# A change to a kernel

A Trainium2 kernel in Tile for eight cores. Each change is traced through the code before it is run; then its result is given, and at the end why.

## The inputs

From the reference program:

~~~python
kernel_name = 'mk_flamingo_gated_d1_seqx_r8_65a035'
~~~

The reference program's inputs, by name, type and shape, before any split over the cores:

~~~text
x: bfloat16 [4, 512, 128]
ctx_1024: bfloat16 [4, 77, 128]
g_xattn: bfloat16 [1]
g_ffn: bfloat16 [1]
L0_xattn_Wq: bfloat16 [128, 128]
L0_xattn_Wkv: bfloat16 [256, 128]
L0_xattn_Wout: bfloat16 [128, 128]
L0_xattn_bout: bfloat16 [128]
L0_ffn_Wg: bfloat16 [128, 8]
L0_ffn_W1: bfloat16 [8, 128, 512]
L0_ffn_b1: bfloat16 [8, 512]
L0_ffn_W2: bfloat16 [8, 512, 128]
L0_ffn_b2: bfloat16 [8, 128]
~~~

## The kernel

This version passes the check below. Lines that stand in the diff are not repeated here, as marked.

~~~python
# ... lines 1 to 5 stand in the diff
    get_dma_mask_from_physical,
    logical_to_physical_core_id,
)
BF16 = mybir.dt.bfloat16
F32 = mybir.dt.float32
# ... lines 11 to 30 stand in the diff
    ctx = ins["ctx_1024"]
    Wq, Wkv, Wout, bout = (ins["L0_xattn_" + k] for k in ("Wq", "Wkv", "Wout", "bout"))
# ... lines 33 to 310 stand in the diff
~~~

## The check

Each version is built for the chip and then run in the instruction-level simulator with its race detector on. The run must end, and the outputs must be finite and agree with the reference within bounds. A version can fail by a data race, a semaphore race, a deadlock, NaN or inf, wrong values, a read of memory that it has not written, or a refusal by the build. The simulator fills memory that was never written with NaN and refuses most reads of bytes that still belong to an earlier tile. Tile gives a tile its slot at its first write; tiles of one tag take their slots in the order in which the code first writes them, while other ready work may be reordered; a deadlock over slots is found when the kernel is built.

## Change 1, to the kernel above

~~~diff
--- before.py
+++ after.py
@@ -1,5 +1,4 @@
 import concourse.bass as bass
-import concourse.tile as tile
 from concourse import mybir
 from concourse.libnrt import (
     PhysicalAddress,
@@ -11,20 +10,17 @@
 AF = mybir.ActivationFunctionType
 ALU = mybir.AluOpType
 AX = mybir.AxisListType
+ET = mybir.EngineType
 KEYS = 77
-NH = 16
-HD = 8
 CH = 103
 NE = 8
 EPS = 1e-5
-SCALE = HD ** -0.5
+SCALE = 8 ** -0.5
 def input_shard_spec():
     return {
         "x": (("core_a", "core_b"), "hbm", None),
         "ctx_1024": (("core_a", "core_b"), None, None),
     }
-def bcast(ap, n):
-    return ap.partition_broadcast(n)
 def kernel(tc, ins, outs):
     nc = tc.nc
     x = ins["x"]
@@ -33,278 +29,351 @@
     Wg, W1, b1, W2, b2 = (ins["L0_ffn_" + k] for k in ("Wg", "W1", "b1", "W2", "b2"))
     out = outs[0]
     from contextlib import ExitStack
-    es = ExitStack()
-    with es:
+    with ExitStack() as es:
         cp = es.enter_context(tc.tile_pool(name="const", bufs=1))
         wp = es.enter_context(tc.tile_pool(name="work", bufs=2))
-        pS = es.enter_context(tc.tile_pool(name="pS", bufs=4, space=bass.MemoryType.PSUM))
+        hp = es.enter_context(tc.tile_pool(name="hp", bufs=4))
+        pS = es.enter_context(tc.tile_pool(name="pS", bufs=6, space=bass.MemoryType.PSUM))
         pM = es.enter_context(tc.tile_pool(name="pM", bufs=2, space=bass.MemoryType.PSUM))
-        pY = es.enter_context(tc.tile_pool(name="pY", bufs=2, space=bass.MemoryType.PSUM))
-        def C(shape, dt, name):
-            return cp.tile(shape, dt, name=name)
-        nc.scalar.preload_act_table_set("natural_log_exp_and_others")
-        x_sb = C([128, 2, 128], BF16, "x_sb")
-        nc.sync.dma_start(out=x_sb[:], in_=x[0].rearrange("(p j) d -> p j d", j=2))
-        ctx_sb = C([KEYS, 128], BF16, "ctx_sb")
-        nc.scalar.dma_start(out=ctx_sb[:], in_=ctx[0])
-        wkv_sb = C([128, 2, 128], BF16, "wkv_sb")
-        nc.sync.dma_start(out=wkv_sb[:], in_=Wkv[:, :].rearrange("(s p) i -> p s i", p=128))
-        wq_sb = C([128, 128], BF16, "wq_sb")
-        nc.scalar.dma_start(out=wq_sb[:], in_=Wq[:, :])
-        wo_sb = C([128, 128], BF16, "wo_sb")
-        nc.sync.dma_start(out=wo_sb[:], in_=Wout[:, :])
-        w1_sb = C([128, NE, 512], BF16, "w1_sb")
-        w1b_sb = C([128, NE, 512], BF16, "w1b_sb")
-        w1p = C([128, NE, 512], BF16, "w1p")
-        w2_sb = C([128, NE, 512], BF16, "w2_sb")
-        w1v = W1[:, :, :].rearrange("e d f -> d e f")
-        for a in range(0, NE, 4):
-            nc.sync.dma_start(out=w1_sb[:, a:a + 4], in_=w1v[:, a:a + 4])
-            nc.sync.dma_start(
-                out=w1b_sb[:, a:a + 4],
-                in_=W1[a:a + 4, 127, :].partition_broadcast(128))
-        nc.sync.dma_start(out=w1p[127:128, :, :], in_=b1[:, :].unsqueeze(0))
-        w2v = W2[:, :, :].rearrange("e (p c) d -> p e (c d)", c=4)
-        for a in range(0, NE, 4):
-            nc.sync.dma_start(out=w2_sb[:, a:a + 4], in_=w2v[:, a:a + 4])
-        gx = C([128, 2], BF16, "gx")
-        nc.gpsimd.dma_start(out=gx[:, 0:1], in_=ins["g_xattn"][:].partition_broadcast(128))
-        nc.gpsimd.dma_start(out=gx[:, 1:2], in_=ins["g_ffn"][:].partition_broadcast(128))
-        bo_sb = C([128, 128], BF16, "bo_sb")
-        nc.gpsimd.dma_start(out=bo_sb[:], in_=bout[:].partition_broadcast(128))
-        wg_sb = C([128, NE], BF16, "wg_sb")
-        wgb_sb = C([128, NE], BF16, "wgb_sb")
-        nc.gpsimd.dma_start(out=wg_sb[:], in_=Wg[:, :])
-        nc.gpsimd.dma_start(out=wgb_sb[:], in_=Wg[127, :].partition_broadcast(128))
-        b2p = C([128, 128], BF16, "b2p")
-        nc.vector.memset(b2p[:], 0.0)
-        nc.gpsimd.dma_start(out=b2p[0:NE, :], in_=b2[:, :])
-        ident = C([128, 128], BF16, "ident")
-        nc.gpsimd.memset(ident[:], 1.0)
-        nc.gpsimd.affine_select(out=ident[:], in_=ident[:], compare_op=ALU.is_equal, fill=0.0,
-                                base=0, pattern=[[-1, 128]], channel_multiplier=1)
-        mask4 = C([128, 4, 4], BF16, "mask4")
-        nc.gpsimd.memset(mask4[:], 1.0)
-        nc.gpsimd.affine_select(out=mask4[:], in_=mask4[:], compare_op=ALU.is_ge, fill=0.0,
-                                base=0, pattern=[[-32, 4], [-8, 4]], channel_multiplier=1)
-        nc.gpsimd.affine_select(out=mask4[:], in_=mask4[:], compare_op=ALU.is_ge, fill=0.0,
-                                base=7, pattern=[[32, 4], [8, 4]], channel_multiplier=-1)
-        mk = C([128, 4], F32, "mk")
-        nc.vector.tensor_reduce(out=mk[:], in_=mask4[:].rearrange("p q h -> p h q"), op=ALU.add, axis=AX.X)
-        mrow = C([CH, 3, 4], F32, "mrow")
-        nc.gpsimd.memset(mrow[:], 1.0)
-        nc.gpsimd.affine_select(out=mrow[:], in_=mrow[:], compare_op=ALU.is_ge, fill=0.0,
-                                base=0, pattern=[[CH, 3], [-KEYS, 4]], channel_multiplier=1)
-        nc.gpsimd.affine_select(out=mrow[:], in_=mrow[:], compare_op=ALU.is_ge, fill=0.0,
-                                base=KEYS - 1, pattern=[[-CH, 3], [KEYS, 4]], channel_multiplier=-1)
-        selT = C([128, 3 * CH], BF16, "selT")
-        sel4 = C([32, 3 * CH], BF16, "sel4")
-        for q in range(4):
-            sl = selT[32 * q:32 * q + 32, :]
-            nc.gpsimd.memset(sl, 1.0)
-            nc.gpsimd.affine_select(out=sl, in_=sl, compare_op=ALU.is_ge, fill=0.0,
-                                    base=0, pattern=[[1, 3 * CH]], channel_multiplier=-KEYS)
-            nc.gpsimd.affine_select(out=sl, in_=sl, compare_op=ALU.is_ge, fill=0.0,
-                                    base=KEYS - 1, pattern=[[-1, 3 * CH]], channel_multiplier=KEYS)
-        nmp = C([128, 2, 4, 32], BF16, "nmp")
-        nc.gpsimd.memset(nmp[:], 0.0)
-        cpad = C([128, 2, 128], BF16, "cpad")
-        nc.gpsimd.memset(cpad[:], 0.0)
-        xn2 = C([128, 2, 128], BF16, "xn2")
-        nc.gpsimd.memset(xn2[:, :, 127:128], 1.0)
-        eps_t = C([128, 1], F32, "eps_t")
-        nc.vector.memset(eps_t[:], EPS)
-        kmT = C([128, 3 * CH], BF16, "kmT")
-        nc.vector.memset(kmT[:, 308:309], 0.0)
-        ctr = C([128, 3 * CH], BF16, "ctr")
-        nc.vector.memset(ctr[:, 308:309], 0.0)
-        vm = C([CH, 3, 4, 4, 9], BF16, "vm")
-        nc.vector.tensor_copy(out=vm[:, :, :, :, 8], in_=mrow[:].unsqueeze(3).to_broadcast([CH, 3, 4, 4]))
-        tg = C([128, 2], F32, "tg")
-        nc.scalar.activation(out=tg[:], in_=gx[:], func=AF.Exp, scale=2.0)
-        nc.vector.tensor_scalar(tg[:], tg[:], 1.0, None, ALU.add)
-        nc.vector.reciprocal(tg[:], tg[:])
-        nc.vector.tensor_scalar(tg[:], tg[:], -2.0, 1.0, ALU.mult, ALU.add)
-        def layernorm_stats(src_ap, mv, j):
-            st = wp.tile([128, 6], F32, name="st")
-            nc.vector.bn_stats(out=st[:], in_=src_ap)
-            nc.vector.bn_aggr(out=mv[:, j, :], in_=st[:])
-        mv1 = C([128, 2, 2], F32, "mv1")
-        for j in range(2):
-            layernorm_stats(x_sb[:, j, :], mv1, j)
-        rs1 = C([128, 2], F32, "rs1")
-        nc.scalar.activation(out=rs1[:], in_=mv1[:, :, 1], func=AF.Ln, bias=eps_t[:])
-        nc.scalar.activation(out=rs1[:], in_=rs1[:], func=AF.Exp, scale=-0.5)
-        xn1 = C([128, 2, 128], BF16, "xn1")
-        for j in range(2):
-            nc.vector.tensor_scalar(xn1[:, j, :], x_sb[:, j, :], mv1[:, j, 0:1], rs1[:, j:j + 1],
-                                    ALU.subtract, ALU.mult)
-        def T(src, parts, ptile):
-            nc.tensor.transpose(ptile, src, ident[0:parts, 0:parts])
-        pt = pM.tile([128, KEYS], BF16, name="m")
-        T(ctx_sb[:], KEYS, pt[:])
-        nc.vector.tensor_copy(out=ctr[:, 0:308].rearrange("p (h k) -> p h k", h=4),
-                              in_=pt[:].unsqueeze(1).to_broadcast([128, 4, KEYS]))
-        pw = pM.tile([128, 4, 128], BF16, name="m")
-        T(wkv_sb[:, 0, :], 128, pw[:, 0, :])
-        T(wkv_sb[:, 1, :], 128, pw[:, 1, :])
-        T(wq_sb[:], 128, pw[:, 2, :])
-        T(wo_sb[:], 128, pw[:, 3, :])
-        wT = C([128, 4, 128], BF16, "wT")
-        nc.scalar.copy(out=wT[:, 0, :], in_=pw[:, 0, :])
-        nc.scalar.copy(out=wT[:, 1, :].rearrange("p (h q d) -> p q h d", h=4, q=4),
-                       in_=pw[:, 1, :].rearrange("p (q h d) -> p q h d", h=4, q=4))
-        nc.scalar.copy(out=wT[:, 2:4, :], in_=pw[:, 2:4, :])
-        pk = pM.tile([128, KEYS], F32, name="m")
-        nc.tensor.matmul(pk[:], lhsT=wT[:, 0, :], rhs=ctr[:, 0:KEYS], start=True, stop=True)
-        nc.vector.tensor_tensor(out=kmT[:, 0:308].rearrange("p (h k) -> p h k", h=4),
-                                in0=pk[:].unsqueeze(1).to_broadcast([128, 4, KEYS]),
-                                in1=mk[:].unsqueeze(2).to_broadcast([128, 4, KEYS]), op=ALU.mult)
-        px = pM.tile([128, 2, 128], BF16, name="m")
-        for j in range(2):
-            T(xn1[:, j, :], 128, px[:, j, :])
-        xnT = C([128, 256], BF16, "xnT")
-        nc.scalar.copy(out=xnT[:], in_=px[:].rearrange("p j t -> p (j t)"))
-        pq = pM.tile([128, 256], F32, name="m")
-        nc.tensor.matmul(pq[:], lhsT=wT[:, 2, :], rhs=xnT[:], start=True, stop=True)
-        qT = C([128, 256], BF16, "qT")
-        nc.scalar.copy(out=qT[:], in_=pq[:])
-        pv = pM.tile([CH, 3, 128], F32, name="m")
+        gath = nc.dram_tensor("gath_rows", [2, 8, 128, 128], BF16)
+        with tc.manual_schedule(engines={ET.PE, ET.Activation, ET.DVE, ET.Pool, ET.SP}):
+            body(tc, nc, x, ctx, Wq, Wkv, Wout, bout, Wg, W1, b1, W2, b2, ins, out, cp, wp, hp, pS, pM, gath)
+def body(tc, nc, x, ctx, Wq, Wkv, Wout, bout, Wg, W1, b1, W2, b2, ins, out, cp, wp, hp, pS, pM, gath):
+    act, dve, pool, pe, sp = nc.scalar, nc.vector, nc.gpsimd, nc.tensor, nc.sync
+    def C(shape, dt, name):
+        return cp.tile(shape, dt, name=name)
+    x_sb = C([128, 2, 128], BF16, "x_sb")
+    ctx_sb = C([KEYS, 128], BF16, "ctx_sb")
+    wk_sb = C([128, 128], BF16, "wk_sb")
+    wv_sb = C([128, 128], BF16, "wv_sb")
+    wq_sb = C([128, 128], BF16, "wq_sb")
+    wo_sb = C([128, 128], BF16, "wo_sb")
+    w1_sb = C([128, NE, 512], BF16, "w1_sb")
+    w1b_sb = C([128, NE, 512], BF16, "w1b_sb")
+    w1p = C([128, NE, 512], BF16, "w1p")
+    w2_sb = C([128, NE, 512], BF16, "w2_sb")
+    gx = C([128, 2], BF16, "gx")
+    bo_sb = C([1, 128], BF16, "bo_sb")
+    wg_sb = C([128, NE], BF16, "wg_sb")
+    wgb_sb = C([128, NE], BF16, "wgb_sb")
+    b2_sb = C([NE, 128], BF16, "b2_sb")
+    w1v = W1[:, :, :].rearrange("e d f -> d e f")
+    w2v = W2[:, :, :].rearrange("e (p c) d -> p e (c d)", c=4)
+    act.dma_start(out=wk_sb[:], in_=Wkv[0:128, :])
+    act.dma_start(out=wq_sb[:], in_=Wq[:, :])
+    act.preload_act_table_set("natural_log_exp_and_others")
+    sp.dma_start(out=x_sb[:, 0, :], in_=x[0, 0:128, :])
+    sp.dma_start(out=ctx_sb[:], in_=ctx[0])
+    sp.dma_start(out=x_sb[:, 1, :], in_=x[0, 128:256, :])
+    pool.dma_start(out=wv_sb[:], in_=Wkv[128:256, :])
+    def w1_load(a, b):
+        sp.dma_start(out=w1_sb[:, a:b], in_=w1v[:, a:b])
+    def w1b_load(a, b):
+        sp.dma_start(out=w1b_sb[:, a:b], in_=W1[a:b, 127, :].partition_broadcast(128))
+    def w2_load(a, b):
+        sp.dma_start(out=w2_sb[:, a:b], in_=w2v[:, a:b])
+    w1_load(0, 2)
+    sp.dma_start(out=gx[:, 0:1], in_=ins["g_xattn"][:].partition_broadcast(128))
+    sp.dma_start(out=gx[:, 1:2], in_=ins["g_ffn"][:].partition_broadcast(128))
+    w1b_load(0, 4)
+    w1_load(2, 4)
+    sp.dma_start(out=w1p[127:128, :, :], in_=b1[:, :].unsqueeze(0))
+    sp.dma_start(out=wg_sb[:], in_=Wg[:, :])
+    w2_load(0, 2)
+    w1_load(4, 8)
+    w1b_load(4, 8)
+    w2_load(2, 5)
+    w2_load(5, 8)
+    ident = C([128, 128], BF16, "ident")
+    pool.memset(ident[:], 1.0)
+    pool.affine_select(out=ident[:], in_=ident[:], compare_op=ALU.is_equal, fill=0.0,
+                       base=0, pattern=[[-1, 128]], channel_multiplier=1)
+    pool.dma_start(out=wo_sb[:], in_=Wout[:, :])
+    mrow = C([CH, 3, 4], F32, "mrow")
+    pool.memset(mrow[:], 1.0)
+    pool.affine_select(out=mrow[:], in_=mrow[:], compare_op=ALU.is_ge, fill=0.0,
+                       base=0, pattern=[[CH, 3], [-KEYS, 4]], channel_multiplier=1)
+    pool.affine_select(out=mrow[:], in_=mrow[:], compare_op=ALU.is_ge, fill=0.0,
+                       base=KEYS - 1, pattern=[[-CH, 3], [KEYS, 4]], channel_multiplier=-1)
+    pool.dma_start(out=bo_sb[:], in_=bout[:].unsqueeze(0))
+    pool.dma_start(out=wgb_sb[:], in_=Wg[127, :].partition_broadcast(128))
+    pool.dma_start(out=b2_sb[:], in_=b2[:, :])
+    nmp = C([128, 2, 4, 32], BF16, "nmp")
+    dve.memset(nmp[:], 0.0)
+    xn2 = C([128, 2, 128], BF16, "xn2")
+    dve.memset(xn2[:, :, 127:128], 1.0)
+    ones1 = C([1, 128], BF16, "ones1")
+    dve.memset(ones1[:], 1.0)
+    kmT = C([128, 3 * CH], BF16, "kmT")
+    dve.memset(kmT[:, 308:309], 0.0)
+    ctr = C([128, 3 * CH], BF16, "ctr")
+    dve.memset(ctr[:, 308:309], 0.0)
+    selT = C([128, 3 * CH], BF16, "selT")
+    dve.memset(selT[:, 308:309], 0.0)
+    idv = ident[:].rearrange("p (q h d) -> p h q d", q=4, h=4)
+    mk = C([128, 4], F32, "mk")
+    dve.tensor_reduce(out=mk[:], in_=idv, op=ALU.add, axis=AX.XY)
+    sm4 = C([128, 4], F32, "sm4")
+    dve.tensor_reduce(out=sm4[:], in_=ident[:].rearrange("p (q z) -> p z q", q=4)[:, 0:4, :],
+                      op=ALU.add, axis=AX.X)
+    dve.tensor_copy(out=selT[:, 0:308].rearrange("p (h k) -> p h k", h=4),
+                    in_=sm4[:].unsqueeze(2).to_broadcast([128, 4, KEYS]))
+    vm = C([CH, 3, 4, 4, 9], BF16, "vm")
+    dve.tensor_copy(out=vm[:, :, :, :, 8], in_=mrow[:].unsqueeze(3).to_broadcast([CH, 3, 4, 4]))
+    def T(src, parts, dst):
+        pe.transpose(dst, src, ident[0:parts, 0:parts])
+    def ln(src, dst, n, name):
+        st = wp.tile([128, 6], F32, name="st")
+        dve.bn_stats(out=st[:], in_=src)
+        mv = wp.tile([128, 2], F32, name="mv")
+        dve.bn_aggr(out=mv[:], in_=st[:])
+        rs = wp.tile([128, 1], F32, name="rs")
+        pool.tensor_scalar(rs[:], mv[:, 1:2], EPS, -0.5, ALU.add, ALU.pow)
+        dve.tensor_scalar(dst, src[:, 0:n], mv[:, 0:1], rs[:], ALU.subtract, ALU.mult)
+    xn1 = C([128, 2, 128], BF16, "xn1")
+    wT = C([128, 4, 128], BF16, "wT")
+    xnT = C([128, 2, 128], BF16, "xnT")
+    qT = C([128, 2, 128], BF16, "qT")
+    pk0 = pM.tile([128, 128], BF16, name="m")
+    T(wk_sb[:], 128, pk0[:])
+    act.copy(out=wT[:, 0, :], in_=pk0[:])
+    pq0 = pS.tile([128, 128], BF16, name="s")
+    T(wq_sb[:], 128, pq0[:])
+    act.copy(out=wT[:, 2, :], in_=pq0[:])
+    pt = pS.tile([128, KEYS], BF16, name="s")
+    T(ctx_sb[:], KEYS, pt[:])
+    ln(x_sb[:, 0, :], xn1[:, 0, :], 128, "a")
+    dve.tensor_copy(out=ctr[:, 0:308].rearrange("p (h k) -> p h k", h=4),
+                    in_=pt[:].unsqueeze(1).to_broadcast([128, 4, KEYS]))
+    pk = pM.tile([128, KEYS], F32, name="m")
+    pe.matmul(pk[:], lhsT=wT[:, 0, :], rhs=ctr[:, 0:KEYS], start=True, stop=True)
+    px = pS.tile([128, 128], BF16, name="s")
+    T(xn1[:, 0, :], 128, px[:])
+    act.copy(out=xnT[:, 0, :], in_=px[:])
+    pq = pS.tile([128, 128], F32, name="s")
+    pe.matmul(pq[:], lhsT=wT[:, 2, :], rhs=xnT[:, 0, :], start=True, stop=True)
+    dve.tensor_tensor(out=kmT[:, 0:308].rearrange("p (h k) -> p h k", h=4),
+                      in0=pk[:].unsqueeze(1).to_broadcast([128, 4, KEYS]),
+                      in1=mk[:].unsqueeze(2).to_broadcast([128, 4, KEYS]), op=ALU.mult)
+    act.copy(out=qT[:, 0, :], in_=pq[:])
+    pv0 = pM.tile([128, 128], BF16, name="m")
+    T(wv_sb[:], 128, pv0[:])
+    act.copy(out=wT[:, 1, :].rearrange("p (h q d) -> p q h d", h=4, q=4),
+             in_=pv0[:].rearrange("p (q h d) -> p q h d", h=4, q=4))
+    ln(x_sb[:, 1, :], xn1[:, 1, :], 128, "a")
+    tg = C([128, 2], F32, "tg")
+    tge = C([128, 2], F32, "tge")
+    x1 = C([128, 2, 128], F32, "x1")
+    xn2T = C([128, 2, 128], BF16, "xn2T")
+    cgate = C([128, 2, NE], F32, "cgate")
+    cb = C([128, 2, NE], BF16, "cb")
+    acc = C([128, 2, 128], F32, "acc")
+    out_t = [C([128, 128], BF16, f"out_t{j}") for j in range(2)]
+    wgp = C([128, NE], BF16, "wgp")
+    nmT = C([128, 2, 128], BF16, "nmT")
+    prs = {}
+    pms = {}
+    pos = {}
+    def R(q):
+        return slice(32 * q, 32 * q + 32)
+    def score(j, q):
+        pm = pS.tile([128, 512], F32, name="s")
+        pe.matmul(pm[:, 0:308], lhsT=qT[R(q), j, :], rhs=kmT[R(q), 0:308], start=True, stop=True)
+        pms[j, q] = pm
+    def rmax(j, q):
+        dve.tensor_reduce(out=nmp[:, j, q, 0:4],
+                          in_=pms[j, q][:, 0:308].rearrange("p (h k) -> p h k", h=4),
+                          op=ALU.max, axis=AX.X, negate=True)
+    def maxT(j, h):
+        pn = pM.tile([128, 128], BF16, name="m")
+        sl = slice(64 * h, 64 * h + 64)
+        T(nmp[:, j, 2 * h:2 * h + 2, :].rearrange("p q z -> p (q z)"), 128, pn[sl, :])
+        act.copy(out=nmT[sl, j, :], in_=pn[sl, :])
+    def scoreT(j, h):
+        ps = {}
+        for q in (2 * h, 2 * h + 1):
+            ps[q] = pS.tile([128, 512], F32, name="s")
         for c in range(3):
-            nc.tensor.matmul(pv[:, c, :], lhsT=ctr[:, c * CH:(c + 1) * CH], rhs=wT[:, 1, :],
-                             start=True, stop=True)
-        nc.vector.tensor_tensor(
-            out=vm[:].rearrange("p c h q n -> p (c h) q n")[:, :, :, 0:8],
-            in0=pv[:].rearrange("p c (h q d) -> p (c h) q d", h=4, q=4),
-            in1=mrow[:].rearrange("p c h -> p (c h)").unsqueeze(2).unsqueeze(3).to_broadcast([CH, 12, 4, 8]),
-            op=ALU.mult)
-        xb = C([128, 2, 128], F32, "xb")
-        tgb = C([128, 128], F32, "tgb")
-        nc.gpsimd.tensor_scalar(tgb[:], bo_sb[:], tg[:, 0:1], None, ALU.mult)
-        for j in range(2):
-            nc.gpsimd.tensor_tensor(out=xb[:, j, :], in0=tgb[:], in1=x_sb[:, j, :], op=ALU.add)
-        wgp = C([128, NE], BF16, "wgp")
-        nc.gpsimd.tensor_tensor(out=wgp[:], in0=wg_sb[:], in1=wgb_sb[:], op=ALU.subtract)
-        for e in range(NE):
-            nc.gpsimd.tensor_tensor(out=w1p[0:127, e, :], in0=w1_sb[0:127, e, :],
-                                    in1=w1b_sb[0:127, e, :], op=ALU.subtract)
-        x1 = C([128, 2, 128], F32, "x1")
-        mv2 = C([128, 2, 2], F32, "mv2")
-        rs2 = C([128, 2], F32, "rs2")
-        xn2T = C([128, 2, 128], BF16, "xn2T")
-        cgate = C([128, 2, NE], F32, "cgate")
-        acc = C([128, 2, 128], F32, "acc")
-        out_t = C([128, 2, 128], BF16, "out_t")
-        for j in range(2):
-            qs = qT[:, j * 128:(j + 1) * 128]
-            for q in range(4):
-                r = slice(32 * q, 32 * q + 32)
-                pm = pS.tile([128, 512], F32, name="s")
-                nc.tensor.matmul(pm[:, 0:308], lhsT=qs[r], rhs=kmT[r, 0:308], start=True, stop=True)
-                nc.vector.tensor_reduce(out=nmp[:, j, q, 0:4],
-                                        in_=pm[:, 0:308].rearrange("p (h k) -> p h k", h=4),
-                                        op=ALU.max, axis=AX.X, negate=True)
-            pn = pM.tile([128, 128], BF16, name="m")
-            T(nmp[:, j].rearrange("p q h -> p (q h)"), 128, pn[:])
-            nmT = wp.tile([128, 128], BF16, name="nmT")
-            nc.scalar.copy(out=nmT[:], in_=pn[:])
-            po = pM.tile([128, 4, 4, 9], F32, name="m")
-            for q in range(4):
-                r = slice(32 * q, 32 * q + 32)
-                ps = pS.tile([128, 512], F32, name="s")
-                for c in range(3):
-                    o = ps[0:CH, c * 128:(c + 1) * 128]
-                    nc.tensor.matmul(o, lhsT=kmT[r, c * CH:(c + 1) * CH], rhs=qs[r],
-                                     start=True, stop=False)
-                    nc.tensor.matmul(o, lhsT=selT[r, c * CH:(c + 1) * CH], rhs=nmT[r],
-                                     start=False, stop=True)
-                pr = wp.tile([CH, 384], BF16, name="pr")
-                nc.scalar.activation(out=pr[:], in_=ps[0:CH, 0:384], func=AF.Exp, scale=SCALE)
-                for c in range(3):
-                    nc.tensor.matmul(po[:, q], lhsT=pr[:, c * 128:(c + 1) * 128], rhs=vm[:, c, :, q, :],
-                                     start=(c == 0), stop=(c == 2))
-            rd = wp.tile([128, 16], F32, name="rd")
-            pov = po[:].rearrange("p q h n -> p (q h) n")
-            nc.vector.reciprocal(rd[:], pov[:, :, 8])
-            on = wp.tile([128, 16, 8], BF16, name="on")
-            nc.vector.tensor_tensor(out=on[:], in0=pov[:, :, 0:8],
-                                    in1=rd[:].unsqueeze(2).to_broadcast([128, 16, 8]), op=ALU.mult)
-            pn = pM.tile([128, 128], BF16, name="m")
-            T(on[:].rearrange("p h d -> p (h d)"), 128, pn[:])
-            onT = wp.tile([128, 128], BF16, name="onT")
-            nc.scalar.copy(out=onT[:], in_=pn[:])
-            pp = pM.tile([128, 128], F32, name="m")
-            nc.tensor.matmul(pp[:], lhsT=onT[:], rhs=wT[:, 3, :], start=True, stop=True)
-            nc.vector.scalar_tensor_tensor(x1[:, j, :], pp[:], tg[:, 0:1], xb[:, j, :], ALU.mult, ALU.add)
-            layernorm_stats(x1[:, j, :], mv2, j)
-            nc.scalar.activation(out=rs2[:, j:j + 1], in_=mv2[:, j, 1:2], func=AF.Ln, bias=eps_t[:])
-            nc.scalar.activation(out=rs2[:, j:j + 1], in_=rs2[:, j:j + 1], func=AF.Exp, scale=-0.5)
-            nc.vector.tensor_scalar(xn2[:, j, 0:127], x1[:, j, 0:127], mv2[:, j, 0:1], rs2[:, j:j + 1],
-                                    ALU.subtract, ALU.mult)
-            pn = pM.tile([128, 128], BF16, name="m")
-            T(xn2[:, j, :], 128, pn[:])
-            nc.scalar.copy(out=xn2T[:, j, :], in_=pn[:])
-        for j in range(2):
-            pl = pM.tile([128, NE], F32, name="m")
-            nc.tensor.matmul(pl[:], lhsT=xn2T[0:127, j, :], rhs=wgp[0:127, :], start=True, stop=True)
-            top = wp.tile([128, 8], F32, name="top")
-            nc.vector.max(out=top[:], in_=pl[:])
-            dl = wp.tile([128, NE], F32, name="dl")
-            nc.vector.tensor_scalar(dl[:], pl[:], top[:, 0:1], None, ALU.subtract)
-            ex = wp.tile([128, NE], F32, name="ex")
-            nc.scalar.activation(out=ex[:], in_=dl[:], func=AF.Exp)
-            cu = wp.tile([128, NE], F32, name="cu")
-            sm = wp.tile([128, 1], F32, name="sm")
-            nc.vector.scalar_tensor_tensor(cu[:], pl[:], top[:, 1:2], ex[:], ALU.is_ge, ALU.mult,
-                                           accum_out=sm[:])
-            rsm = wp.tile([128, 1], F32, name="rsm")
-            nc.vector.reciprocal(rsm[:], sm[:])
-            nc.vector.tensor_scalar(cgate[:, j, :], cu[:], rsm[:], tg[:, 1:2], ALU.mult, ALU.mult)
-            nc.vector.tensor_copy(out=cpad[:, j, 0:NE], in_=cgate[:, j, :])
-            pn = pM.tile([128, 128], BF16, name="m")
-            T(cpad[:, j, :], 128, pn[:])
-            cT = wp.tile([128, 128], BF16, name="cT")
-            nc.scalar.copy(out=cT[:], in_=pn[:])
-            pb = pM.tile([128, 128], F32, name="m")
-            nc.tensor.matmul(pb[:], lhsT=cT[:], rhs=b2p[:], start=True, stop=True)
-            nc.vector.tensor_tensor(out=acc[:, j, :], in0=pb[:], in1=x1[:, j, :], op=ALU.add)
-            for e in range(NE):
-                ph = pS.tile([128, 512], F32, name="s")
-                for c in range(4):
-                    nc.tensor.matmul(ph[:, c * 128:(c + 1) * 128], lhsT=w1p[:, e, c::4],
-                                     rhs=xn2T[:, j, :], start=True, stop=True)
-                hT = wp.tile([128, 512], BF16, name="hT")
-                if e % 4 != 3:
-                    nc.scalar.activation(out=hT[:], in_=ph[:], func=AF.Relu)
-                else:
-                    nc.vector.tensor_scalar(hT[:], ph[:], 0.0, None, ALU.max)
-                py = pY.tile([128, 128], F32, name="y")
-                for c in range(4):
-                    nc.tensor.matmul(py[:], lhsT=hT[:, c * 128:(c + 1) * 128],
-                                     rhs=w2_sb[:, e, c * 128:(c + 1) * 128],
-                                     start=(c == 0), stop=(c == 3))
-                dst = acc[:, j, :] if e < NE - 1 else out_t[:, j, :]
-                nc.vector.scalar_tensor_tensor(dst, py[:], cgate[:, j, e:e + 1], acc[:, j, :],
-                                               ALU.mult, ALU.add)
-        gath = C([128, 8, 256], BF16, "gath")
-        ov = out[:, :, :].flatten_outer_dims().rearrange("(r p j) d -> p r (j d)", r=8, p=128)
-        total = 0
-        with tc.collective(replica_groups=[list(range(8))], shared_outs=[gath[:]], sems=1) as cc:
-            (recv,) = cc.sems
-            for arm in tc.SwitchCoreId([mybir.EngineType.Pool, mybir.EngineType.SP], n=256):
-                rank = arm.logical % 8
-                t_phys = logical_to_physical_core_id(arm.logical - rank, arm.node_id_4, trn_type="TRN2")
-                if rank != 0:
-                    pa = PhysicalAddress.from_phys(t_phys, node_id=arm.node_id_4)
-                    mask = get_dma_mask_from_physical(arm.pa.phys, t_phys)
-                    cc.remote_dma(gath[:, rank, :], out_t[:].rearrange("p j d -> p (j d)"),
-                                  remote_sem=recv, pid=pa.pnc, routing_id=pa.rid, dma_engine_mask=mask)
-                else:
-                    tot = 0
-                    for r in range(1, 8):
-                        s = logical_to_physical_core_id(arm.logical + r, arm.node_id_4, trn_type="TRN2")
-                        tot += get_dma_mask_from_physical(s, t_phys).bit_count()
-                    nc.sync.dma_start(out=ov[:, 0, :], in_=out_t[:].rearrange("p j d -> p (j d)"))
-                    cc.wait_entry_barrier(synchronizes=[gath[:]])
-                    cc.wait_inc(recv, tot, acquire=[gath[:]])
-                    nc.sync.dma_start(out=ov[:, 1:8, :], in_=gath[:, 1:8, :])
+            for q in (2 * h, 2 * h + 1):
+                pe.matmul(ps[q][0:CH, c * 128:(c + 1) * 128], lhsT=kmT[R(q), c * CH:(c + 1) * CH],
+                          rhs=qT[R(q), j, :], start=True, stop=False)
+            for q in (2 * h, 2 * h + 1):
+                pe.matmul(ps[q][0:CH, c * 128:(c + 1) * 128], lhsT=selT[R(q), c * CH:(c + 1) * CH],
+                          rhs=nmT[R(q), j, :], start=False, stop=True)
+        for q in (2 * h, 2 * h + 1):
+            pr = hp.tile([CH, 384], BF16, name="pr")
+            act.activation(out=pr[:], in_=ps[q][0:CH, 0:384], func=AF.Exp, scale=SCALE)
+            prs[j, q] = pr
+    def av(j, q):
+        if q == 0:
+            pos[j] = pM.tile([128, 4, 4, 9], F32, name="m")
+        for c in range(3):
+            pe.matmul(pos[j][:, q], lhsT=prs[j, q][:, c * 128:(c + 1) * 128], rhs=vm[:, c, :, q, :],
+                      start=(c == 0), stop=(c == 2))
+    def attn_out(j):
+        po = pos[j]
+        rd = wp.tile([128, 16], F32, name="rd")
+        pov = po[:].rearrange("p q h n -> p (q h) n")
+        dve.reciprocal(rd[:], pov[:, :, 8])
+        on = wp.tile([128, 16, 8], BF16, name="on")
+        dve.tensor_tensor(out=on[:], in0=pov[:, :, 0:8],
+                          in1=rd[:].unsqueeze(2).to_broadcast([128, 16, 8]), op=ALU.mult)
+        pn = pM.tile([128, 128], BF16, name="m")
+        T(on[:].rearrange("p h d -> p (h d)"), 128, pn[:])
+        onT = wp.tile([128, 128], BF16, name="onT")
+        dve.tensor_copy(out=onT[:], in_=pn[:])
+        pp = pM.tile([128, 128], F32, name="m")
+        pe.matmul(pp[:], lhsT=ones1[:], rhs=bo_sb[:], start=True, stop=False)
+        pe.matmul(pp[:], lhsT=onT[:], rhs=wT[:, 3, :], start=False, stop=True)
+        dve.scalar_tensor_tensor(x1[:, j, :], pp[:], tg[:, 0:1], x_sb[:, j, :], ALU.mult, ALU.add)
+        ln(x1[:, j, :], xn2[:, j, 0:127], 127, "b")
+        pn = pM.tile([128, 128], BF16, name="m")
+        T(xn2[:, j, :], 128, pn[:])
+        dve.tensor_copy(out=xn2T[:, j, :], in_=pn[:])
+    gst = {}
+    def gate_a(j):
+        pl = pM.tile([128, NE], F32, name="m")
+        pe.matmul(pl[:], lhsT=xn2T[0:127, j, :], rhs=wgp[0:127, :], start=True, stop=True)
+        top = wp.tile([128, 8], F32, name="top")
+        dve.max(out=top[:], in_=pl[:])
+        dl = wp.tile([128, NE], F32, name="dl")
+        dve.tensor_scalar(dl[:], pl[:], top[:, 0:1], None, ALU.subtract)
+        ex = wp.tile([128, NE], F32, name="ex")
+        act.activation(out=ex[:], in_=dl[:], func=AF.Exp)
+        cu = wp.tile([128, NE], F32, name="cu")
+        sm = wp.tile([128, 1], F32, name="sm")
+        dve.scalar_tensor_tensor(cu[:], pl[:], top[:, 1:2], ex[:], ALU.is_ge, ALU.mult, accum_out=sm[:])
+        rsm = wp.tile([128, 1], F32, name="rsm")
+        dve.reciprocal(rsm[:], sm[:])
+        dve.tensor_scalar(cgate[:, j, :], cu[:], rsm[:], tg[:, 1:2], ALU.mult, ALU.mult)
+        dve.tensor_scalar(cb[:, j, :], cu[:], rsm[:], tg[:, 1:2], ALU.mult, ALU.mult)
+    def gate_b(j):
+        pn = pM.tile([128, 128], BF16, name="m")
+        T(cb[:, j, :], 128, pn[0:NE, :])
+        cT = wp.tile([NE, 128], BF16, name="cT")
+        dve.tensor_copy(out=cT[:], in_=pn[0:NE, :])
+        pb = pM.tile([128, 128], F32, name="m")
+        pe.matmul(pb[:], lhsT=cT[:], rhs=b2_sb[:], start=True, stop=True)
+        dve.tensor_tensor(out=acc[:, j, :], in0=pb[:], in1=x1[:, j, :], op=ALU.add)
+    def fold(e, eng):
+        eng.tensor_tensor(out=w1p[0:127, e, :], in0=w1_sb[0:127, e, :], in1=w1b_sb[0:127, e, :],
+                          op=ALU.subtract)
+    pool.tensor_tensor(out=wgp[:], in0=wg_sb[:], in1=wgb_sb[:], op=ALU.subtract)
+    for e in range(3):
+        fold(e, pool)
+    for q in range(4):
+        score(0, q)
+    px = pM.tile([128, 128], BF16, name="m")
+    T(xn1[:, 1, :], 128, px[:])
+    act.copy(out=xnT[:, 1, :], in_=px[:])
+    pq = pM.tile([128, 128], F32, name="m")
+    pe.matmul(pq[:], lhsT=wT[:, 2, :], rhs=xnT[:, 1, :], start=True, stop=True)
+    act.copy(out=qT[:, 1, :], in_=pq[:])
+    rmax(0, 0)
+    rmax(0, 1)
+    score(1, 0)
+    score(1, 1)
+    maxT(0, 0)
+    rmax(0, 2)
+    rmax(0, 3)
+    scoreT(0, 0)
+    score(1, 2)
+    score(1, 3)
+    maxT(0, 1)
+    rmax(1, 0)
+    rmax(1, 1)
+    scoreT(0, 1)
+    pw = pM.tile([128, 128], BF16, name="m")
+    T(wo_sb[:], 128, pw[:])
+    act.copy(out=wT[:, 3, :], in_=pw[:])
+    pv = pM.tile([CH, 3, 128], F32, name="m")
+    for c in range(3):
+        pe.matmul(pv[:, c, :], lhsT=ctr[:, c * CH:(c + 1) * CH], rhs=wT[:, 1, :], start=True, stop=True)
+    dve.tensor_tensor(
+        out=vm[:].rearrange("p c h q n -> p (c h) q n")[:, :, :, 0:8],
+        in0=pv[:].rearrange("p c (h q d) -> p (c h) q d", h=4, q=4),
+        in1=mrow[:].rearrange("p c h -> p (c h)").unsqueeze(2).unsqueeze(3).to_broadcast([CH, 12, 4, 8]),
+        op=ALU.mult)
+    maxT(1, 0)
+    scoreT(1, 0)
+    rmax(1, 2)
+    rmax(1, 3)
+    av(0, 0)
+    av(0, 1)
+    av(0, 2)
+    av(0, 3)
+    act.activation(out=tge[:], in_=gx[:], func=AF.Exp, scale=2.0)
+    maxT(1, 1)
+    scoreT(1, 1)
+    dve.tensor_scalar(tge[:], tge[:], 1.0, None, ALU.add)
+    dve.reciprocal(tge[:], tge[:])
+    dve.tensor_scalar(tg[:], tge[:], -2.0, 1.0, ALU.mult, ALU.add)
+    attn_out(0)
+    fold(3, pool)
+    fold(4, pool)
+    ys = {}
+    hts = {}
+    def ffn1(j, e, eng):
+        ph = pS.tile([128, 512], F32, name="s")
+        for c in range(4):
+            pe.matmul(ph[:, c * 128:(c + 1) * 128], lhsT=w1p[:, e, c::4], rhs=xn2T[:, j, :],
+                      start=True, stop=True)
+        hT = hp.tile([128, 512], BF16, name="hT")
+        if eng is act:
+            act.activation(out=hT[:], in_=ph[:], func=AF.Relu)
+        else:
+            dve.tensor_scalar(hT[:], ph[:], 0.0, None, ALU.max)
+        hts[j, e] = hT
+    def ffn2(j, e):
+        if e % 4 == 0:
+            ys[j] = pS.tile([128, 4, 128], F32, name="s")
+        y = ys[j][:, e % 4, :]
+        for c in range(4):
+            pe.matmul(y, lhsT=hts[j, e][:, c * 128:(c + 1) * 128],
+                      rhs=w2_sb[:, e, c * 128:(c + 1) * 128], start=(c == 0), stop=(c == 3))
+        return y
+    def comb(j, e, y):
+        dst = acc[:, j, :] if e < NE - 1 else out_t[j][:]
+        dve.scalar_tensor_tensor(dst, y, cgate[:, j, e:e + 1], acc[:, j, :], ALU.mult, ALU.add)
+    gate_a(0)
+    ffn1(0, 0, act)
+    ffn1(0, 1, act)
+    for q in range(4):
+        av(1, q)
+    gate_b(0)
+    attn_out(1)
+    fold(5, pool)
+    fold(6, dve)
+    fold(7, dve)
+    gate_a(1)
+    pend = None
+    seq = [(0, e) for e in range(NE)] + [(1, e) for e in range(NE)]
+    for i, (j, e) in enumerate(seq):
+        if i + 2 < len(seq):
+            j2, e2 = seq[i + 2]
+            ffn1(j2, e2, dve if (j2, e2) in ((0, 5), (1, 2), (1, 5)) else act)
+        y = ffn2(j, e)
+        comb(j, e, y)
+        if i == 4:
+            gate_b(1)
+    orow = out[:, :, :].flatten_outer_dims().rearrange("(r j p) d -> j r p d", r=8, j=2)
+    with tc.collective(replica_groups=[list(range(8))], shared_outs=[gath[:]], sems=2) as cc:
+        for arm in tc.SwitchCoreId([ET.Pool, ET.SP], n=256):
+            rank = arm.logical % 8
+            t_phys = logical_to_physical_core_id(arm.logical - rank, arm.node_id_4, trn_type="TRN2")
+            if rank != 0:
+                pa = PhysicalAddress.from_phys(t_phys, node_id=arm.node_id_4)
+                mask = get_dma_mask_from_physical(arm.pa.phys, t_phys)
+                for j in range(2):
+                    cc.remote_dma(gath[j, rank], out_t[j][:], remote_sem=cc.sems[j], pid=pa.pnc,
+                                  routing_id=pa.rid, dma_engine_mask=mask)
+            else:
+                tot = 0
+                for r in range(1, 8):
+                    s = logical_to_physical_core_id(arm.logical + r, arm.node_id_4, trn_type="TRN2")
+                    tot += get_dma_mask_from_physical(s, t_phys).bit_count()
+                cc.wait_entry_barrier(synchronizes=[gath[:]])
+                for j in range(2):
+                    sp.dma_start(out=orow[j, 0], in_=out_t[j][:])
+                    cc.wait_inc(cc.sems[j], tot, acquire=[gath[j]])
+                    sp.dma_start(out=orow[j, 1:8], in_=gath[j, 1:8])
~~~

### Trace

1. Hunks, in order.
 - Header: drops the `tile` import and `bcast`, adds `ET`, and writes `SCALE` as `8 ** -0.5`.
 - Pools: `pS` 4→6 bufs, `pY` removed, `pM` 2, new `hp` with 4. `gath` becomes a DRAM tensor `[2, 8, 128, 128]`. The body runs under `tc.manual_schedule` for five engines.
 - Loads: `x_sb` is split by row halves, `Wkv` is split into `wk_sb`/`wv_sb`, and `bo_sb` is `[1, 128]`.
 - Masks: `mk` and `selT` are derived from `ident`.
 - Layernorm: `rs` comes from Pool `ALU.pow`.
 - Attention: `score`, `rmax`, `maxT`, `scoreT`, `av` are interleaved by hand.
 - `attn_out`: bias enters through `ones1`/`bo_sb`.
 - Gate: `cb` replaces `cpad`, `b2_sb` replaces `b2p`.
 - FFN: `ys` holds four experts per bank; folds are split between Pool and DVE.
 - Collective: two semaphores, two remote DMAs per sender, `orow` instead of `ov`.

2. PSUM space. `pS` 6 + `pM` 2 = 8 banks. The largest tiles are `[128, 512]` F32 and `[128, 4, 128]` F32, both exactly 2 KiB. `pv` takes 3·128·4 = 1536 B, and `pos` takes 4·4·9·4 = 576 B. This fits all 8 banks exactly.

3. Are the new masks equal to the old? `idv` is `p h q d`; reducing XY gives `mk[p,h]` = 1 where (p//8)%4 = h, as `mask4` summed over q did. `sm4[p,z]` sums `ident[p, 32q+z]` over q, so it is 1 where p%32 = z, for z = 0..3. Copied over 77 keys, this gives the old `selT` rows 0..3. Old row 4 had a 1 at column 308; `nmp` is zero at z = 4, so dropping it changes nothing. Column 308 of `kmT`, `ctr` and `selT` is memset. All three are fully written before reads.

4. Token order. `x_sb[:, j, :]` holds row j·128+p. `orow` with `(r j p) d -> j r p d` puts `out_t[j]` at r·256+j·128+p. Load and store agree, although both differ from the old `(p j)` split.

5. `maxT(j,h)`: is the output legal? `nmp[:, j, 2h:2h+2, :]` gives `[128, 64]`; its transpose is `[64, 128]` at `pn[sl, :]`, starting at partition 0 or 64, a legal column tile start. `act.copy` moves only `pn[sl, :]`, so the unwritten half is never read. `scoreT(j,h)` uses `nmT[R(q), j]` for q = 2h, 2h+1 only, exactly the rows written.

6. `scoreT` accumulation. For c = 0 the order is kmT(q0) start, kmT(q1) start, selT(q0) add, selT(q1) add. Each q has its own `ps[q]` tile, hence its own bank. Within one bank the c group ends before c = 1 issues its `start=True`. The Trainium skill's PSUM page says a first matmul clears written-bits over its whole bank and quadrants, but not the data; no open group loses its bits. Each bank is fed by one row tile only, so the warning about different row tiles in one bank does not apply here.

7. `pp`: `lhsT=ones1[:]` has K=1 and the next matmul K=128, into one bank. Both start at row 0 and the second uses those rows too; matmuls are stated to start and complete in order. The start covers M=128 and all 128 columns, so the second adds everywhere. Result onT·Wo + bout, then times `tg` plus x: algebraically the former value.

8. `pr` slots: could four bufs deadlock? First writes: (0,0),(0,1),(0,2),(0,3), then (1,0) in `scoreT(1, 0)`, which precedes `av(0, 0)` in the code. The ACT exp for (1,0) needs the slot of (0,0), released by `av(0,0)` on PE. On PE, `av(0,0)` follows only the scoreT(1,0) matmuls, which need `nmT` (copied on ACT before that exp) and two `pS` slots freed by earlier exps. `av(0,0)` also needs `vm`, whose DVE multiply precedes it and needs `pv` from earlier on PE, and a `pM` slot. The two previous `pM` tiles are `pv`, freed by that multiply, and the `maxT(1,0)` tile, freed by an ACT copy ahead of the blocked exp. PE advances and ACT resumes; per-engine order contains no cycle. scoreT(1,1) then waits on `av(0,2)` and `av(0,3)`, already issued.

9. `pS` slots by hand. `pq0, pt, px, pq` are 1–4; score(0,0..3) are 5–8, with 7 and 8 reusing 1 and 2. score(1,0),(1,1) reuse 3 and 4. scoreT(0,0) takes the slots freed by `rmax(0,0)`, `rmax(0,1)`. score(1,2),(1,3) take those of `rmax(0,2)`, `rmax(0,3)`, which stand earlier on DVE and wait for no later PE work. scoreT(0,1) uses freed score(1,0),(1,1) or exp slots. No wait points backwards.

10. `pM` later. `pos[0]` occupies one slot; `maxT(1,1)` uses the other; `attn_out(0)` frees pos[0] after `on`. `pl` of `gate_a(0)` and `pos[1]` then fill both. `gate_b(0)` needs `pl` freed by the DVE `cu` step, which needs the ACT `ex`; ACT reaches it before the relus. Its `pb` needs its `pn` freed by the `cT` copy while `pos[1]` stays. DVE performs that copy before touching `attn_out(1)`. This closes.

11. FFN loop. i = 0: ffn1(0,2), ffn2(0,0), comb. i = 7: ffn1(1,1), ffn2(0,7), whose comb writes `out_t[0]`. i = 15: no ffn1, ffn2(1,7), comb into `out_t[1]`. At most three `hT` are live, with four bufs. `ys[j]` packs e%4; each start clears bits after earlier groups have closed, and their data stay. DVE `comb` reading the bank while PE writes the next expert would be a bank conflict, but same-bank accesses by two engines within a tensor are serialized. `acc[:, 1]` is first read at i = 8, after `gate_b(1)` at i = 4.

12. Folds. 0–2 precede ffn1(0,0); 3 and 4 precede the loop; 5–7 stand before it. `w1p[127:128]` is loaded by DMA, and rows 0:127 by folds. Folds on either engine read SBUF only, both inputs starting at partition 0. Every `w1p` byte has a writer.

13. New operands. Pool `tensor_scalar` reads `mv` and writes `rs`, both SBUF, so Pool never touches PSUM. Whether `ALU.pow` is taken there the Trainium skill does not say; numerically (var+eps)^-0.5 equals the old Ln/Exp form. `pl` is the only PSUM tensor of the `cu` instruction. `cT` `[8,128]` and `b2_sb` `[8,128]` make a full K=8 product, with no padding needed. `tge` is finished before `tg` is read in `attn_out(0)`.

14. Collective. Each sender issues one remote DMA per j on `cc.sems[j]`, and rank 0 waits `tot` on each. The mask counts are per DMA, so `tot` per semaphore is right; separate semaphores mean that j = 1 completions cannot fill j = 0's count. The Trainium skill's DMA page warns of exactly that sharing, and it is avoided. `gath[j, rank]` slices for different senders are disjoint; rank 0 reads only `gath[j, 1:8]`, after `acquire=[gath[j]]`. Slot 0 is never read. The store shapes are `[7,128,128]` on both sides. Does a remote write into a DRAM tensor build? The skill's hang page counts a remote DMA into HBM as a real form; the builder's own handling is not printed.

15. Forecast. No fault follows from the printed lines. The riskiest new accesses are the read of `gath[j, 1:8]`, closed by `cc.wait_inc(cc.sems[j], tot, acquire=[gath[j]])`, and the fifth `pr` tile, closed by `av(0, 0)` not depending on the blocked exp. Residual doubt lies in the builder's acceptance of the DRAM target, Pool `pow` and the slot order. A pass is expected.

Verdict before the run: it passes the check (chance of passing: 75 in 100).

### Result

The version was refused by the build.

~~~text
AssertionError: tensor_scalar on nc.gpsimd: op0=add and op1=pow must each be one of bypass, add, subtract, mult, max, min, is_equal, is_gt, is_ge, is_le, is_lt, the Pool engine's TENSOR_SCALAR op set (neuron-cc: NCC_IXCG966 "Instruction engine check failed (Pool)"; a bit-vector op pair is a Vector-engine-only form there, NCC_IBIR766). not_equal and the bit-vector ops run on nc.vector.tensor_scalar; divide, pow, mod and abs_max on neither engine's tensor_scalar
~~~

## Trying a fix

Step 13 left the acceptance of Pool `ALU.pow` open, and the message settles it: in `ln`, `pool.tensor_scalar` has `op0=add`, which is allowed, and `op1=pow`, which is not. It adds that neither engine's `tensor_scalar` takes pow, so DVE is no refuge; Ln and Exp on ACT, with an `eps_t` bias, must supply `rs`.

~~~diff
--- before.py
+++ after.py
@@ -105,4 +105,6 @@
     ones1 = C([1, 128], BF16, "ones1")
     dve.memset(ones1[:], 1.0)
+    eps_t = C([128, 1], F32, "eps_t")
+    dve.memset(eps_t[:], EPS)
     kmT = C([128, 3 * CH], BF16, "kmT")
     dve.memset(kmT[:, 308:309], 0.0)
@@ -129,5 +131,6 @@
         dve.bn_aggr(out=mv[:], in_=st[:])
         rs = wp.tile([128, 1], F32, name="rs")
-        pool.tensor_scalar(rs[:], mv[:, 1:2], EPS, -0.5, ALU.add, ALU.pow)
+        act.activation(out=rs[:], in_=mv[:, 1:2], func=AF.Ln, bias=eps_t[:])
+        act.activation(out=rs[:], in_=rs[:], func=AF.Exp, scale=-0.5)
         dve.tensor_scalar(dst, src[:, 0:n], mv[:, 0:1], rs[:], ALU.subtract, ALU.mult)
     xn1 = C([128, 2, 128], BF16, "xn1")
~~~

The refused instruction is gone, and exp(-0.5 * ln(var + eps)) is the form that passed before, from the table set already preloaded. `eps_t` holds 4 bytes of data per partition and is written before the first `ln`. ACT gains two instructions per call, but none stands between `scoreT(1, 0)` and `av(0, 0)`, so the wait of the fifth `pr` is unchanged. The main risk is a second refusal hidden so far, most likely at the DRAM `gath` in the collective. Chance of passing: 62 in 100.

The patched version passed the check.

The run confirms that no second refusal lay behind the first; it shows nothing of a chip, where the patched version was not run. The patch cures the fault for the check and gives up one part of the change, `rs` on Pool. "Ln and Exp on ACT, with an `eps_t` bias, must supply `rs`" is too strong: the message bars `pow` from `tensor_scalar` alone. The printed code has no other `ALU.pow` to mend.

## Why change 1 failed

The rule that decides the case is a closed set of operations per engine and instruction, and both operations of a pair must belong to it. It comes from the build's message. The builder's assertion fires while `ln` is being traced, before anything is simulated, so neither the order of the engines nor the place of the operands matters.

Before the change these lines were safe because no instruction carried `pow`: `rs1` and `rs2` came from `AF.Ln` and `AF.Exp` activations with `eps_t` as bias, and the Vector engine's `tensor_scalar` used only operations such as subtract, mult, add and max.

On a chip. The build refuses this version, so no program exists and nothing reaches a chip.

The trace in hindsight. Step 13 left the deciding point open. It placed both operands in SBUF, raised whether `ALU.pow` is taken on Pool, then turned to numerical equality. An equal value says nothing of whether the instruction is legal.

The misjudgement is in step 15: it ranked the `gath` read and the fifth `pr` tile as the riskiest accesses, listed Pool `pow` only as residual doubt and forecast a pass. The printed code gave a signal: the change took the reciprocal square root off the `AF.Ln`/`AF.Exp` pair, and this is the only `ALU.pow` in the printed lines, so none of them vouched for it. The closed list that decides it is printed in the message alone; someone who knew the builder's list for that engine could have settled it from the one line.

Step 10 holds: `top`, `dl` and `cu` all read `pl`, and `cu` is the last of them, so it is the step that frees the slot. The patched version keeps the PSUM, slot and collective code of steps 2, 8, 9 and 14, and it passed the check.

To carry over. When a change moves arithmetic to another engine's instruction, or gives an instruction an operation that it did not carry before, check each `op0` and `op1` against what that engine accepts for that very instruction; an equal value, or an operand in the right memory, does not make the operation legal.
